# A change to a kernel

A Trainium2 kernel in raw Bass. Each change is traced through the code before it is run; then its result is given, and at the end why.

## The inputs

From the reference program:

~~~python
kernel_name = 'mk_seq_preln_d4_jaxref_r8_61da82'
~~~

The reference program's inputs, by name, type and shape:

~~~text
L0_attn_x: float32 [4, 512, 128]
L0_attn_Wq: float32 [128, 128]
L0_attn_Wk: float32 [128, 128]
L0_attn_Wv: float32 [256, 128]
L0_attn_Wg: float32 [256, 128]
L0_attn_Wgk1: float32 [32, 128]
L0_attn_Wgk2: float32 [128, 32]
L0_attn_bgk2: float32 [128]
L0_attn_Wout: float32 [128, 256]
L0_attn_rms_w: float32 [64]
L0_ffn_w_gate: float32 [16, 128]
L0_ffn_w1_e: float32 [16, 64, 128]
L0_ffn_w3_e: float32 [16, 64, 128]
L0_ffn_w2_e: float32 [16, 128, 64]
L0_ffn_w1_s: float32 [128, 128]
L0_ffn_w3_s: float32 [128, 128]
L0_ffn_w2_s: float32 [128, 128]
L1_attn_q_a: float32 [16, 128, 64]
L1_attn_q_b: float32 [16, 64, 8]
L1_attn_k_a: float32 [16, 128, 64]
L1_attn_k_b: float32 [16, 64, 8]
L1_attn_v_w: float32 [128, 128]
L1_attn_v_b: float32 [128]
L1_attn_o_w: float32 [128, 128]
L1_attn_o_b: float32 [128]
L1_ffn_up: float32 [8, 256, 128]
L1_ffn_gate: float32 [8, 256, 128]
L1_ffn_down: float32 [8, 128, 256]
L1_ffn_router: float32 [8, 128]
L1_ffn_w_up_s: float32 [256, 128]
L1_ffn_w_gate_s: float32 [256, 128]
L1_ffn_w_down_s: float32 [128, 256]
L2_attn_ln1_g: float32 [128]
L2_attn_ln1_b: float32 [128]
L2_attn_ln2_g: float32 [128]
L2_attn_ln2_b: float32 [128]
L2_attn_ca_sub_w: float32 [2, 384, 128]
L2_attn_ca_Wl_w: float32 [1, 2]
L2_attn_ca_W_w: float32 [384, 128]
L2_attn_ca_B_w: float32 [384, 128]
L2_attn_ca_sub_b: float32 [2, 384]
L2_attn_ca_Wl_b: float32 [1, 2]
L2_attn_ca_W_b: float32 [384]
L2_attn_ca_B_b: float32 [384]
L2_attn_cp_sub_w: float32 [2, 128, 128]
L2_attn_cp_Wl_w: float32 [1, 2]
L2_attn_cp_W_w: float32 [128, 128]
L2_attn_cp_B_w: float32 [128, 128]
L2_attn_cp_sub_b: float32 [2, 128]
L2_attn_cp_Wl_b: float32 [1, 2]
L2_attn_cp_W_b: float32 [128]
L2_attn_cp_B_b: float32 [128]
L2_attn_cf_sub_w: float32 [2, 512, 128]
L2_attn_cf_Wl_w: float32 [1, 2]
L2_attn_cf_W_w: float32 [512, 128]
L2_attn_cf_B_w: float32 [512, 128]
L2_attn_cf_sub_b: float32 [2, 512]
L2_attn_cf_Wl_b: float32 [1, 2]
L2_attn_cf_W_b: float32 [512]
L2_attn_cf_B_b: float32 [512]
L2_attn_cm_sub_w: float32 [2, 128, 512]
L2_attn_cm_Wl_w: float32 [1, 2]
L2_attn_cm_W_w: float32 [128, 512]
L2_attn_cm_B_w: float32 [128, 512]
L2_attn_cm_sub_b: float32 [2, 128]
L2_attn_cm_Wl_b: float32 [1, 2]
L2_attn_cm_W_b: float32 [128]
L2_attn_cm_B_b: float32 [128]
L2_ffn_w1_w: float32 [512, 128]
L2_ffn_w1_s: float32 [512]
L2_ffn_w2_w: float32 [512, 128]
L2_ffn_w2_s: float32 [512]
L2_ffn_h1_w: float32 [512, 512]
L2_ffn_h1_s: float32 [512]
L2_ffn_h2_w: float32 [512, 512]
L2_ffn_h2_s: float32 [512]
L2_ffn_w3_w: float32 [128, 512]
L2_ffn_w3_s: float32 [128]
L3_attn_Wq: float32 [1024, 128]
L3_attn_bq: float32 [1024]
L3_attn_Wk: float32 [1024, 128]
L3_attn_bk: float32 [1024]
L3_attn_Wv: float32 [1024, 128]
L3_attn_bv: float32 [1024]
L3_attn_Wo: float32 [128, 1024]
L3_attn_bo: float32 [128]
L3_ffn_wg: float32 [128, 8]
L3_ffn_w1: float32 [8, 128, 512]
L3_ffn_b1: float32 [8, 512]
L3_ffn_w2: float32 [8, 512, 128]
L3_ffn_b2: float32 [8, 128]
~~~

## The kernel

This version passes the check below. Parts that the changes do not touch are left out, as marked.

~~~python
from contextlib import ExitStack
import concourse.bass as bass
from concourse import mybir
import numpy as np
STAGES = (0, 1, 2, 3, 4, 5, 6, 7)
ALU = mybir.AluOpType
ACT = mybir.ActivationFunctionType
AX = mybir.AxisListType
F32 = mybir.dt.float32
F32R = mybir.dt.float32r
BF16 = mybir.dt.bfloat16
U32 = mybir.dt.uint32
P = 128
B, S, D = 4, 512, 128
# ... lines 15 to 36 left out
    def wait(self, n=None):
# ... lines 38 to 43 left out
class Shared:
    def __init__(self, nc, ctx, weights, extra):
        self.nc, self.weights, self.extra = nc, weights, extra
        self.x = ctx.enter_context(nc.sbuf_tensor("x_resid", [P, NT, D], F32))
# ... lines 48 to 56 left out
        if 3 in weights:
            self.fields_cleared = ctx.enter_context(nc.semaphore("fields_cleared"))
            self.sorted_put = ctx.enter_context(nc.semaphore("sorted_rows_put"))
            self.sorted_stored = ctx.enter_context(nc.semaphore("sorted_y_stored"))
# ... lines 61 to 106 left out
class LayerNorm:
# ... lines 108 to 150 left out
    def scaled(self, dve, c):
        dve.wait_ge(self.s_rstd, c + 1)
        if c >= 2 and self.keep is None:
            dve.wait_ge(self.s_T, c - 1)
        for i in range(TPC):
            t = c * TPC + i
            self.sh.nc.vector.tensor_scalar(self.xn_tile(c, i), self.src[:, t, :], self.mv[:, t, 0:1],
                                            self.rstd[:, t:t + 1], ALU.subtract, ALU.mult).then_inc(self.s_xn, 1)
# ... lines 159 to 188 left out
    def copied(self, act, c, ps=None):
        nc = self.sh.nc
        act.wait_ge(self.s_T, c + 1)
        dst, ps = self.sh.xnT[:, c * S:(c + 1) * S], self.ps[c % 2][:, :] if ps is None else ps
        if self.split and self.affine:
            nc.scalar.activation(self.hi[:, c * S:(c + 1) * S], ps, ACT.Identity, bias=self.affine[1],
                                 scale=self.affine[0]).then_inc(self.s_hi, 1)
        elif self.split:
            nc.scalar.copy(self.hi[:, c * S:(c + 1) * S], ps).then_inc(self.s_hi, 1)
        if self.affine:
            last = nc.scalar.activation(dst, ps, ACT.Identity, bias=self.affine[1], scale=self.affine[0])
        else:
            last = nc.scalar.copy(dst, ps)
        last.then_inc(self.ready, 1)
# ... lines 203 to 210 left out
    def scalar(self, act):
        for c in range(B):
            self.copied(act, c)
# ... lines 214 to 220 left out
    def scalar(self, which=None):
# ... lines 222 to 228 left out
def ranks(nc, st, rank, s, before, gt, eq, parts=(0, 1, 2)):
# ... lines 230 to 252 left out
def gated_linear_attention(sh, stage, heads=4, dk=32, dv=64, rank=32, gate_norm=32.0, rms_eps=1e-5):
# ... lines 254 to 259 left out
    with ExitStack() as ctx:
# ... lines 261 to 265 left out
        ln = LayerNorm(sh, ctx, tag, [ps_o[:, 0, :], ps_o[:, 1, :]])
# ... lines 267 to 300 left out
        s_y, s_x = sem("y_ready"), sem("x_updated")
# ... lines 302 to 336 left out
        def emptied(job):
# ... lines 338 to 344 left out
            return [({"gk": s_gk, "z": s_z, "b": s_bs, "kd": s_kd, "y": s_x}[what], c + 1 + sum(job[2:]))]
# ... lines 346 to 417 left out
        def _(pe):
# ... lines 419 to 534 left out
            def project_out(c):
# ... lines 536 to 542 left out
                last.then_inc(s_y, 1)
# ... lines 544 to 549 left out
            def project_half(k):
# ... lines 551 to 557 left out
                last.then_inc(s_y, 1)
# ... lines 559 to 591 left out
        def _(act):
# ... lines 593 to 661 left out
            def turned_o(c):
                act.wait_ge(s_ogT, c + 1)
                if c:
                    act.wait_ge(s_y, c)
                for k in range(2):
                    nc.scalar.copy(ogT[:, k, :], ps_o[:, k, :]).then_inc(s_ogTs, 1)
            def turned_half(k):
                act.wait_ge(s_ogT, B + k)
                if k == 0:
                    act.wait_ge(s_y, B - 1)
# ... lines 672 to 674 left out
            ln.copied(act, 0)
            project(0)
            ln.copied(act, 1)
# ... lines 678 to 684 left out
            ln.copied(act, 2)
            ln.copied(act, 3)
# ... lines 687 to 714 left out
        def _(dve):
# ... lines 716 to 745 left out
            def scaled(c, levels):
                q, k = qT[:, c % 2, :], kT[:, c % 2, :]
                for n in levels:
                    dve.wait_ge(s_fac, c * NF + n + 1)
                    if n == 0:
                        dve.wait_ge(s_qk, (c + 1) * 2)
                        dve.wait_ge(s_qx[c % 2], (c // 2 + 1) * heads * 16)
                        if c == 0:
                            dve.wait_ge(s_cleared, 3)
                    if c and n <= FAR:
                        dve.wait_ge(s_round, ROUNDS * (c - 1) + 2)
                    if c and n > FAR:
                        dve.wait_ge(s_round, ROUNDS * (c - 1) + 2 + n - FAR)
                    m = GLA_LEVELS[n]
                    f = blocks(fac[:, n, :], m)
                    last = nc.vector.tensor_tensor(blocks(zkq[:, n, :], m)[:, :, 0:m], f[:, :, 0:m], blocks(k, m)[:, :, 0:m],
                                                   MUL)
                    if n < FAR:
                        last = nc.vector.tensor_tensor(blocks(zkq[:, n, :], m)[:, :, m:], f[:, :, m:], blocks(q, m)[:, :, m:],
                                                       MUL)
                    else:
                        last = nc.vector.tensor_tensor(
                            zq[:, n - FAR, :, :].rearrange("p h (n u) -> p h n u", u=m),
                            f[:, :, m:].unsqueeze(1).broadcast_to([P, heads, S // (2 * m), m]),
                            qx[:, c % 2, :, :].rearrange("p h (n u) -> p h n u", u=2 * m)[:, :, :, m:], MUL)
                    last.then_inc(s_zkq, 1)
# ... lines 772 to 847 left out
            def residual(c):
                dve.wait_ge(s_y, c + 1)
                nc.vector.tensor_tensor(sh.x[:, tiles(c), :], sh.x[:, tiles(c), :],
                                        odd_bank("y", c).rearrange("p (t d) -> p t d", t=TPC), ADD).then_inc(s_x, 1)
# ... lines 852 to 869 left out
            def residual_half(k):
                dve.wait_ge(s_y, B + k)
                ts = slice((B - 1) * TPC + k * TPC // 2, (B - 1) * TPC + (k + 1) * TPC // 2)
                nc.vector.tensor_tensor(sh.x[:, ts, :], sh.x[:, ts, :],
                                        odd_bank("y", B - 1, k).rearrange("p (t d) -> p t d", t=TPC)[:, two(k), :],
                                        ADD).then_inc(s_x, 1)
            ln.stats_of(dve, 0)
            ln.scaled(dve, 0)
# ... lines 878 to 880 left out
            ln.scaled(dve, 1)
# ... lines 882 to 885 left out
            for c in range(2, B):
                ln.scaled(dve, c)
            values(0)
            near_first(0)
            scaled(0, range(2))
            gate_input(1)
            scaled(0, range(2, NL))
            scaled_all(0)
            log_decay(1)
            for c in range(B):
# ... lines 896 to 900 left out
                if c + 1 < B:
                    scaled(c + 1, range(3))
                if c + 2 < B:
                    gate_input(c + 2)
                if c + 1 < B:
                    scaled(c + 1, range(3, NL))
# ... lines 907 to 925 left out
def route_groups(nc, st, part, s, comb, before, gt, eq, small, groups=4, top_groups=2, top=4):
# ... lines 927 to 962 left out
def routed_ffn(sh, stage, n_exp, f_exp, f_shared, score_func, route, part_steps):
# ... lines 964 to 970 left out
    with ExitStack() as ctx:
# ... lines 972 to 980 left out
        ln = LayerNorm(sh, ctx, tag, [ps_comb[0], ps_yT], split=True)
# ... lines 982 to 999 left out
        before = sb("before", [P, n_exp, n_exp], BF16)
# ... lines 1001 to 1009 left out
        s_down, s_yT, s_turned, s_x = sem("down_done"), sem("yT_copied"), sem("y_turned"), sem("x_updated")
# ... lines 1011 to 1057 left out
        def _(pe):
# ... lines 1059 to 1090 left out
            def turn_parts(c):
# ... lines 1092 to 1094 left out
                if c >= 2:
                    pe.wait_ge(s_x, c - 1)
# ... lines 1097 to 1140 left out
        def _(act):
            act.wait_ge(sh.wsem[stage], 16)
            split.scalar(range(2))
            ln.copied(act, 0)
# ... lines 1145 to 1147 left out
            for later in range(1, B):
                ln.copied(act, later)
# ... lines 1150 to 1179 left out
        def _(dve):
            nc.vector.memset(parts_wide[:, :, :], 0.0).then_inc(s_zero, 1)
            def route_part(c, part):
                st = Steps(dve, s_route, c * route_steps + sum(part_steps[:part]), part_steps[part])
                if part < n_parts - 1:
                    route(nc, st, part, scores[:, tiles(c), :], comb[:, :, :], before, gt, eq, small)
                else:
                    split3(nc.vector, st, [parts[:, :, k, :] for k in range(3)], comb[:, :, :],
                           [rest[:, k, :, :] for k in range(2)])
                st.end()
            def update(c):
                dve.wait_ge(s_turned, c + 1)
                nc.vector.tensor_tensor(sh.x[:, tiles(c), :], sh.x[:, tiles(c), :],
                                        ps_route[:, :].rearrange("p (t d) -> p t d", t=TPC), ALU.add).then_inc(s_x, 1)
            ln.stats_of(dve, 0)
            ln.stats_of(dve, 1)
            ln.scaled(dve, 0)
            ln.stats_of(dve, 2)
            ln.scaled(dve, 1)
            dve.wait_ge(s_pick, 4)
            nc.vector.tensor_copy(sel[:, :, :].rearrange("p u f -> p (u f)").rearrange("p (e f) -> p e f", e=n_exp),
                                  pick[:, :].unsqueeze(2).broadcast_to([P, n_exp, f_exp])).then_inc(s_sel, 1)
            ln.low_part(dve, 0)
            ln.stats_of(dve, 3)
            dve.wait_ge(s_zero, 1)
            dve.wait_ge(s_before, 2)
            dve.wait_ge(s_scores, 1)
            for part in range(n_parts):
                route_part(0, part)
                if part < 2:
                    ln.scaled(dve, 2 + part)
            for n in range(total):
                c, u = divmod(n, units)
                dve.wait_ge(s_silu, n + 1)
                if n >= DEEP:
                    dve.wait_ge(s_lo, n - DEEP + 1)
                if u < n_shared:
                    nc.vector.tensor_tensor(hidden[:, n % DEEP, :], silu[:, n % 2, :], ps_up[n % 2][:, :],
                                            ALU.mult).then_inc(s_hidden, 1)
                else:
                    nc.vector.tensor_tensor(gated[:, n % 2, :], silu[:, n % 2, :], ps_up[n % 2][:, :],
                                            ALU.mult).then_inc(s_gated, 1)
                    dve.wait_ge(s_gated, gated_before(n) + 1)
                    nc.vector.tensor_tensor(hidden[:, n % DEEP, :], gated[:, n % 2, :], ps_comb[n % 2][:, :],
                                            ALU.mult).then_inc(s_hidden, 1)
                if c == 0 and units - B + 1 <= u:
                    ln.low_part(dve, u - units + B)
                if c + 1 < B and 1 <= u <= n_parts:
                    if n == 1:
                        dve.wait_ge(s_scores, 2)
                    dve.wait_ge(s_partsT, c + 1)
                    route_part(c + 1, u - 1)
                if u == LAG + 1 and c >= 1:
                    update(c - 1)
            update(B - 1)
def sorted_ffn(sh, stage, n_exp=8, f_exp=256, f_shared=256):
    nc, w, tag = sh.nc, sh.w(stage), f"s{stage}"
# ... lines 1237 to 1242 stand in the diff
        sem = lambda m: sh.sem(f"{tag}_{m}")
        bank = lambda m: ctx.enter_context(nc.psum_tensor(f"{tag}_ps_{m}", [P, S], F32))
        ps_t = [bank(f"turned{i}") for i in range(2)]
        ps_gu = [bank(f"gate_up{i}") for i in range(2)]
        ps_h = [bank(f"hidden{i}") for i in range(2)]
        ps_route, ps_y = bank("route"), bank("y")
        ps_out = [ps_route, ps_y]
        xn = sb("xn", [P, NT, D + 1])
        ln = LayerNorm(sh, ctx, tag, ps_t, keep=xn[:, :, 0:D])
        ones, tri = sb("ones", [P, P], BF16), sb("tri", [P, P], BF16)
        before = sb("before", [P, n_exp, n_exp])
        AT_RUN, AT_LIMIT = n_exp, 2 * n_exp
        AT_J = AT_LIMIT + n_exp * NT
        AT_ROW = AT_J + J
        AT_SPARE = AT_ROW + J
        AT_TOKEN = AT_SPARE + J
        numbers_i = sb("numbers_int", [P, AT_TOKEN + NT], mybir.dt.int32)
        numbers = sb("numbers", [P, AT_TOKEN])
        top, best = sb("top", [P, TPC]), sb("best", [P, TPC])
        val = sb("val", [P, TPC, n_exp])
        chosen = sb("chosen", [P, NT, n_exp], BF16)
        slot_of, picked = sb("slot_of", [P, TPC, n_exp]), sb("picked", [P, TPC, n_exp])
        where, idx = sb("where", [P, NT]), sb("idx", [P, NT], U32)
        filled, n_tiles = sb("filled", [P, n_exp, NT]), sb("n_tiles", [P, n_exp])
        ahead, first = sb("ahead", [P, n_exp, n_exp]), sb("first_tile", [P, n_exp])
        step = sb("row_step", [P, n_exp])
        past, moved = sb("past", [P, J, n_exp - 1]), sb("moved", [P, J, n_exp - 1])
        table, table_i = sb("table", [P, 2, J]), sb("table_int", [P, 2, J], mybir.dt.int32)
        silu_s, hid_s = sb("shared_silu", [P, n_sh, S]), sb("shared_hidden", [P, 2, n_sh, S])
        rows, rowsT = sb("rows", [P, RING, D + 1]), sb("rowsT", [P, 3, P])
        place_i = sb("place_int", [P, J], U32)
        silu_e, hid_e = sb("silu", [P, 2, f_exp]), sb("hidden", [P, 2, f_exp])
        hidT = sb("hiddenT", [P, 2, f_exp])
        y = sb("y", [P, J, D])
        back = sb("back", [P, NT, D])
        run = numbers[:, AT_RUN:AT_LIMIT]
        s_const, s_before, s_int, s_number = sem("constants_made"), sem("before_made"), sem("numbers_made"), sem("numbers_ready")
        s_route = sem("route_steps")
        s_logits, s_chosen, s_count = sem("logits_ready"), sem("choices_ready"), sem("counts_ready")
        s_idx, s_table, s_put = sem("idx_ready"), sem("table_ready"), sh.sorted_put
        s_up, s_silu, s_hid = sem("shared_gate_up_ready"), sem("shared_silu_ready"), sem("shared_hidden_ready")
        s_sdown, s_x = sem("shared_down_done"), sem("x_updated")
        s_rows = [sem(f"rows_loaded{i}") for i in range(RING)]
        s_turn, s_rowsT, s_gu = sem("rows_transposed"), sem("rowsT_ready"), sem("gate_up_ready")
        s_esilu, s_hide, s_hturn, s_hidT = sem("silu_ready"), sem("hidden_ready"), sem("hidden_transposed"), sem("hiddenT_ready")
        s_down, s_y, s_placed, s_out = sem("down_done"), sem("y_ready"), sem("places_ready"), sh.sorted_stored
        s_back = [sem(f"rows_back{c}") for c in range(B)]
        block = ctx.enter_context(nc.Block())
        def ps_logits(c):
            return ps_t[c % 2][:, 0:n_each].rearrange("p (t e) -> p t e", t=TPC)
        def ps_count(c):
            return (ps_y, ps_route)[c % 2][:, 0:n_each + n_exp]
        @block.sync
        def _(sp):
            sh.load_next(sp, stage)
            sp.wait_ge(s_table, 1)
# ... lines 1299 to 1302 left out
            for j in range(J):
# ... lines 1304 to 1307 left out
            sp.wait_ge(s_out, 16 * J)
# ... lines 1309 to 1311 left out
        @block.gpsimd
        def _(pool):
            part = lambda at, n: numbers_i[:, at:at + n]
            nc.gpsimd.iota(part(0, n_exp), pattern=[[-1, n_exp]], base=n_exp, channel_multiplier=0).then_inc(s_int, 1)
            nc.gpsimd.iota(part(AT_RUN, n_exp), pattern=[[T, n_exp]], base=0, channel_multiplier=0).then_inc(s_int, 1)
            nc.gpsimd.iota(part(AT_TOKEN, NT), pattern=[[P, NT]], base=0, channel_multiplier=1).then_inc(s_int, 1)
            ln.rstd_of(pool, 0)
            nc.gpsimd.iota(part(AT_LIMIT, n_exp * NT), pattern=[[T, n_exp], [P, NT]], base=0,
                           channel_multiplier=0).then_inc(s_int, 1)
            nc.gpsimd.iota(part(AT_J, J), pattern=[[1, J]], base=0, channel_multiplier=0).then_inc(s_int, 1)
            nc.gpsimd.iota(part(AT_ROW, J), pattern=[[P, J]], base=0, channel_multiplier=0).then_inc(s_int, 1)
            nc.gpsimd.iota(part(AT_SPARE, J), pattern=[[P, J]], base=T, channel_multiplier=1).then_inc(s_int, 1)
            nc.gpsimd.memset(ones[:, :], 1.0).then_inc(s_const, 1)
            nc.gpsimd.memset(tri[:, :], 1.0).then_inc(s_const, 1)
            ln.rstd_of(pool, 1)
            pool.wait_ge(s_const, 2)
            nc.gpsimd.affine_select(out=tri[:, :], in_=tri[:, :], compare_op=ALU.is_gt, fill=0.0, base=0,
                                    pattern=[[1, P]], channel_multiplier=-1).then_inc(s_const, 1)
            ln.rstd_of(pool, 2)
            make_before(nc, pool, before, n_exp, s_before)
            ln.rstd_of(pool, 3)
            pool.wait_ge(sh.fields_cleared, 16 * SORT_CLEARS)
            for c in range(B):
                pool.wait_ge(s_idx, c + 1)
                for t in range(c * TPC, (c + 1) * TPC):
                    nc.gpsimd.indirect_dma_start(sh.by_expert, bass.IndirectOffsetOnAxis(ap=idx[:, t:t + 1], axis=0),
                                                 xn[:, t, :], None).then_inc(s_put, 16)
            for j in range(J):
                pool.wait_ge(s_placed, j + 1)
                pool.wait_ge(s_y, j + 1)
                nc.gpsimd.indirect_dma_start(sh.by_token, bass.IndirectOffsetOnAxis(ap=place_i[:, j:j + 1], axis=0),
                                             y[:, j, :], None).then_inc(s_out, 16)
        @block.tensor
        def _(pe):
            pe.wait_ge(sh.wsem[stage], 16)
            def logits(c):
                pe.wait_ge(ln.ready, c + 1)
                for i in range(TPC):
                    at = (c * TPC + i) * P
                    last = nc.tensor.matmul(ps_logits(c)[:, i, :], sh.xnT[:, at:at + P], w["router"], start=True, stop=True)
                last.then_inc(s_logits, 1)
            def count(c):
                pe.wait_ge(s_chosen, c + 1)
                if c == 0:
                    pe.wait_ge(s_const, 3)
                if c >= 2:
                    pe.wait_ge(s_idx, c - 1)
                ps, n = ps_count(c), n_each
                flat = chosen[:, tiles(c), :].rearrange("p t e -> p (t e)")
                nc.tensor.matmul(ps[:, 0:n], tri[:, :], flat, start=True, stop=False, skip_group_check=True)
                for i in range(1, TPC):
                    nc.tensor.matmul(ps[:, i * n_exp:n], ones[:, :], flat[:, 0:n - i * n_exp], start=False,
                                     stop=(i == TPC - 1), skip_group_check=True)
                for i in range(TPC):
                    last = nc.tensor.matmul(ps[:, n:n + n_exp], ones[:, :], flat[:, i * n_exp:(i + 1) * n_exp],
                                            start=(i == 0), stop=(i == TPC - 1), skip_group_check=True)
# ... lines 1368 to 1381 stand in the diff
                                                w["down"][:, f * P:(f + 1) * P], start=(f == 0 and i == 0),
                                                stop=(f == n_sh - 1), skip_group_check=True)
                last.then_inc(s_sdown, 1)
            for c in range(2):
# ... lines 1386 to 1409 stand in the diff
                table_i[0:1, 0, :], engines=[mybir.EngineType.PE], min_val=0, max_val=(n_exp - 1) * WIDE,
                skip_runtime_bounds_check_because="each is the number of experts that lie before, times their width")
            def turn(j):
                pe.wait_ge(s_rows[j % RING], 16 * (j // RING + 1))
                pe.wait_ge(*((s_rowsT, j - 1) if j >= 2 else (s_chosen, B)))
# ... lines 1415 to 1421 stand in the diff
                pe.wait_ge(s_hide, j + 1)
                if j >= 2:
                    pe.wait_ge(s_hidT, j - 1)
                for f in range(n_f):
                    last = nc.tensor.transpose(ps_h[j % 2][:, f * P:(f + 1) * P], hid_e[:, j % 2, f * P:(f + 1) * P],
                                               sh.ident[:, :])
                last.then_inc(s_hturn, 1)
            def down(j):
                pe.wait_ge(s_hidT, j + 1)
# ... lines 1431 to 1437 stand in the diff
                                            w_f[:, bass.ds(at[j], D)], start=(f == 0), stop=(f == n_f - 1))
                last.then_inc(s_down, 1)
            turn(0)
            turn(1)
            for j in range(J + 2):
                if j < J:
                    gate_up(j)
                if j + 2 < J:
                    turn(j + 2)
                if j >= 2:
# ... lines 1448 to 1453 stand in the diff
                act.wait_ge(s_up, c * n_sh + f + 1)
                nc.scalar.activation(silu_s[:, f, :], (ps_gu, ps_h)[f][0][:, :], ACT.Silu).then_inc(s_silu, 1)
            def take_rows(j):
                act.wait_ge(s_turn, j + 1)
# ... lines 1458 to 1470 stand in the diff
            take_rows(1)
            for j in range(J + 2):
                if j < J:
                    act.wait_ge(s_gu, j + 1)
                    nc.scalar.activation(silu_e[:, j % 2, :], ps_gu[j % 2][:, 0:f_exp], ACT.Silu).then_inc(s_esilu, 1)
                if j + 2 < J:
                    take_rows(j + 2)
# ... lines 1478 to 1483 stand in the diff
            wide = lambda a: a.unsqueeze(2).broadcast_to([P, a.shape[1], n_exp])
            every = lambda a, n: a.unsqueeze(1).broadcast_to([P, n] + list(a.shape[1:]))
            desc, limit = numbers[:, 0:n_exp], numbers[:, AT_LIMIT:AT_J].rearrange("p (e t) -> p e t", e=n_exp)
            of_j, row_j, spare = numbers[:, AT_J:AT_ROW], numbers[:, AT_ROW:AT_SPARE], numbers[:, AT_SPARE:]
            def choose(c):
                dve.wait_ge(s_logits, c + 1)
                st.then(nc.vector.tensor_reduce(top[:, :], ps_logits(c), AX.X, ALU.max))
                st.then(nc.vector.tensor_tensor(val[:, :, :], ps_logits(c), wide(top[:, :]), ALU.is_equal))
                st.then(nc.vector.tensor_tensor(val[:, :, :], val[:, :, :], every(desc, TPC), ALU.mult))
                st.then(nc.vector.tensor_reduce(best[:, :], val[:, :, :], AX.X, ALU.max))
                nc.vector.tensor_tensor(chosen[:, tiles(c), :], val[:, :, :], wide(best[:, :]),
                                        ALU.is_equal).then_inc(s_chosen, 1)
            def give_slots(c):
                dve.wait_ge(s_count, c + 1)
                within = ps_count(c)[:, 0:n_each].rearrange("p (t e) -> p t e", t=TPC)
                st.then(nc.vector.tensor_tensor(slot_of[:, :, :], within, every(run, TPC), ALU.add))
                st.did(nc.vector.tensor_tensor(picked[:, :, :], slot_of[:, :, :], chosen[:, tiles(c), :], ALU.mult))
                nc.vector.tensor_tensor(run, run, ps_count(c)[:, n_each:], ALU.add).then_inc(s_number, 1)
                st.wait()
                st.then(nc.vector.tensor_reduce(where[:, tiles(c)], picked[:, :, :], AX.X, ALU.add))
                nc.vector.tensor_copy(idx[:, tiles(c)], where[:, tiles(c)]).then_inc(s_idx, 1)
                dve.wait_ge(s_number, 3 + c)
            def tables():
                st.then(nc.vector.tensor_tensor(filled[:, :, :], run.unsqueeze(2).broadcast_to([P, n_exp, NT]), limit,
                                                ALU.is_gt))
                st.then(nc.vector.tensor_reduce(n_tiles[:, :], filled[:, :, :], AX.X, ALU.add))
                dve.wait_ge(s_before, 2)
                st.then(nc.vector.tensor_tensor(ahead[:, :, :], every(n_tiles[:, :], n_exp), before[:, :, :], ALU.mult))
                st.did(nc.vector.tensor_scalar(step[:, :], n_tiles[:, :], float(-P), float(T), ALU.mult, ALU.add))
                st.then(nc.vector.tensor_reduce(first[:, :], ahead[:, :, :], AX.X, ALU.add))
                st.then(nc.vector.tensor_tensor(past[:, :, :], every(first[:, 1:], J),
                                                of_j.unsqueeze(2).broadcast_to([P, J, n_exp - 1]), ALU.is_le))
                st.did(nc.vector.tensor_tensor(moved[:, :, :], past[:, :, :], every(step[:, 0:n_exp - 1], J), ALU.mult))
                st.then(nc.vector.tensor_reduce(table[:, 0, :], past[:, :, :], AX.X, ALU.add))
                st.did(nc.vector.tensor_scalar(table[:, 0, :], table[:, 0, :], float(WIDE), None, ALU.mult))
                st.then(nc.vector.tensor_reduce(table[:, 1, :], moved[:, :, :], AX.X, ALU.add))
                st.end()
                nc.vector.tensor_tensor(table[:, 1, :], table[:, 1, :], row_j, ALU.add).then_inc(s_number, 1)
                dve.wait_ge(s_number, 3 + B)
                nc.vector.tensor_copy(table_i[:, :, :], table[:, :, :]).then_inc(s_table, 1)
            def shared_hidden(c, f):
                dve.wait_ge(s_silu, c * n_sh + f + 1)
                if c >= 2:
                    dve.wait_ge(s_sdown, c - 1)
                nc.vector.tensor_tensor(hid_s[:, c % 2, f, :], silu_s[:, f, :], (ps_gu, ps_h)[f][1][:, :],
                                        ALU.mult).then_inc(s_hid, 1)
            def add_shared(c):
                dve.wait_ge(s_sdown, c + 1)
                nc.vector.tensor_tensor(sh.x[:, tiles(c), :], sh.x[:, tiles(c), :],
                                        ps_y[:, :].rearrange("p (t d) -> p t d", t=TPC), ALU.add).then_inc(s_x, 1)
            ln.stats_of(dve, 0)
            ln.stats_of(dve, 1)
            ln.scaled(dve, 0)
            ln.stats_of(dve, 2)
            ln.scaled(dve, 1)
            ln.stats_of(dve, 3)
            dve.wait_ge(s_int, 7)
            nc.vector.tensor_copy(numbers[:, :], numbers_i[:, 0:AT_TOKEN]).then_inc(s_number, 1)
            nc.vector.tensor_copy(xn[:, :, D], numbers_i[:, AT_TOKEN:]).then_inc(s_number, 1)
            dve.wait_ge(s_number, 2)
# ... lines 1544 to 1566 stand in the diff
                    dve.wait_ge(s_rows[j % RING], 16 * (j // RING + 1))
                    nc.vector.tensor_tensor(place_i[:, j:j + 1], rows[:, j % RING, D:D + 1], spare[:, j:j + 1],
                                            ALU.min).then_inc(s_placed, 1)
                    dve.wait_ge(s_esilu, j + 1)
                    if j >= 2:
                        dve.wait_ge(s_hturn, j - 1)
                    nc.vector.tensor_tensor(hid_e[:, j % 2, :], silu_e[:, j % 2, :], ps_gu[j % 2][:, f_exp:],
                                            ALU.mult).then_inc(s_hide, 1)
                if j >= 1:
                    dve.wait_ge(s_hturn, j)
# ... lines 1577 to 1582 stand in the diff
                                        ALU.add).then_inc(s_x, 1)
def ternary_ffn(sh, stage, hid=512):
    nc, w, tag = sh.nc, sh.w(stage), f"s{stage}"
    n = hid // P
    with ExitStack() as ctx:
        sb = lambda m, shape, dt=F32: ctx.enter_context(nc.sbuf_tensor(f"{tag}_{m}", shape, dt))
        sem = lambda m: sh.sem(f"{tag}_{m}")
        bank = lambda m, shape=(P, S): ctx.enter_context(nc.psum_tensor(f"{tag}_{m}", list(shape), F32))
        ps_a = [bank(f"a{i}") for i in range(2)]
        ps_b = [bank(f"b{i}") for i in range(2)]
        ps_y = [bank(f"y{i}", (P, TPC, D)) for i in range(2)]
        ps_t = [bank(f"t{i}") for i in range(2)]
        ln = LayerNorm(sh, ctx, tag, ps_t, split=True)
        wt = [w[name].rearrange("p (k o) -> p k o", k=n) for name in ("h1", "h2")]
        split = SplitWeights(sh, ctx, tag, [w["w1"], w["w2"]] + [m[:, k, :] for m in wt for k in range(n)])
        silu = sb("silu", [P, 2, S])
        h0 = sb("h0", [P, n, S])
        h1 = sb("h1", [P, n, S])
        h2 = sb("h2", [P, n, S])
        w3s = sb("w3_scaled", [P, n, D])
        s_w3 = sem("w3_scaled_done")
        s_up, s_silu, s_h0 = sem("gate_up_ready"), sem("silu_ready"), sem("h0_ready")
        s_p1, s_h1, s_p2, s_h2 = sem("h1_summed"), sem("h1_ready"), sem("h2_summed"), sem("h2_ready")
        hi, lo = ([sb(f"h{i}_{m}", [P, n, S], F32R) for i in range(2)] for m in ("hi", "lo"))
        s_hi, s_lo = ([sem(f"h{i}_{m}_ready") for i in range(2)] for m in ("hi", "lo"))
        s_y, s_x = sem("y_summed"), sem("x_updated")
        clear = 7 in sh.weights
        if clear:
            empty = sb("empty_slots", [P, SLOTS7 // P, D + 1])
            empty_i = sb("empty_int", [P, SLOTS7 // P], mybir.dt.int32)
        s_empty = sem("empty_slots_made")
        block = ctx.enter_context(nc.Block())
        @block.sync
        def _(sp):
            sh.load_next(sp, stage)
            if clear:
                sp.wait_ge(s_empty, 3)
                sp.dma_start(sh.disp[0:SLOTS7].rearrange("(p r) d -> p r d", p=P), empty[:, :, :]).then_inc(
                    sh.slots_cleared, 16)
                sp.dma_start(sh.outs[0:2 * T].rearrange("(p r) d -> p r d", p=P), empty[:, :, 0:D]).then_inc(
                    sh.slots_cleared, 16)
                sp.wait_ge(sh.slots_cleared, 32)
        @block.gpsimd
        def _(pool):
            ln.rstd_of(pool, 0)
            split.gpsimd(pool, range(2 + n))
            for c in range(B):
                if c == 2 and clear:
                    nc.gpsimd.iota(empty_i[:, :], pattern=[[1, SLOTS7 // P]], base=T,
                                   channel_multiplier=SLOTS7 // P).then_inc(s_empty, 1)
                    nc.gpsimd.memset(empty[:, :, 0:D], 0.0).then_inc(s_empty, 1)
                    pool.wait_ge(s_empty, 2)
                    nc.gpsimd.tensor_copy(empty[:, :, D], empty_i[:, :]).then_inc(s_empty, 1)
                if c + 1 < B:
                    ln.rstd_of(pool, c + 1)
                for i, h in enumerate((h0, h1)):
                    if c == 0 and i == 1:
# ... lines 1640 to 1645 left out
        def _(pe):
            pe.sem_inc(s_p1, 1)
            pe.sem_inc(s_y, 1)
# ... lines 1649 to 1651 left out
            for c in range(B):
# ... lines 1653 to 1688 left out
                pe.wait_ge(s_x, 1 + c)
# ... lines 1690 to 1695 left out
                last.then_inc(s_y, 1)
        @block.scalar
        def _(act):
            act.wait_ge(sh.wsem[stage], 16)
            split.scalar(range(2))
            ln.copied(act, 0)
            split.scalar(range(2, 2 + n))
            for c in range(B):
# ... lines 1704 to 1707 left out
                if c + 1 < B:
                    ln.copied(act, c + 1)
                if c == 0:
                    split.scalar(range(2 + n, 2 + 2 * n))
                for s_sum, first, ps, out, scale, s_out in ((s_p1, 1, ps_a, h1, w["h1_s"], s_h1),
                                                            (s_p2, 0, ps_b, h2, w["h2_s"], s_h2)):
                    for f in range(n):
                        act.wait_ge(s_sum, first + c * n + f + 1)
                        if s_out is s_h2 and f == 0:
                            act.wait_ge(s_y, 1 + c)
# ... lines 1718 to 1720 left out
        def _(dve):
            dve.sem_inc(s_h0, 1)
            dve.sem_inc(s_x, 1)
            ln.stats_of(dve, 0)
            ln.scaled(dve, 0)
# ... lines 1726 to 1733 left out
            for c in range(B):
                for f in range(n):
# ... lines 1736 to 1743 left out
                    if f == 0 and c + 1 < B:
                        ln.scaled(dve, c + 1)
# ... lines 1746 to 1752 left out
                dve.wait_ge(s_y, 1 + c + 1)
                nc.vector.tensor_tensor(sh.x[:, tiles(c), :], sh.x[:, tiles(c), :], ps_y[0][:, :, :],
                                        ALU.add).then_inc(s_x, 1)
# ... lines 1756 to 1784 left out
def causal_plan():
    plan, total = [], B * QUADS
    for q in range(-3, total + 4):
        for name, lag, part in TEMPLATE:
# ... lines 1789 to 1793 left out
            elif name in ("v", "v_done") and g == 0 or name in ("oT", "oT_done", "y", "y_done") and g == QUADS - 1:
                plan.append((name, c))
            elif name not in ("v", "v_done", "oT", "oT_done", "y", "y_done"):
                plan.append((name, q - lag))
    return plan
def causal_attention(sh, stage, ctx, ln, probs, p1, p2, po, pm, wst, qk_bias, s_wst, wv, wo, v_bias, o_bias, scale,
# ... lines 1800 to 1825 left out
    s_oT, s_oTs, s_y, s_x = sem("o_transposed"), sem("oT_in_sbuf"), sem("y_ready"), sem("x_updated")
# ... lines 1827 to 1831 left out
    def emptied(item):
# ... lines 1833 to 1835 left out
        return {"maxT": s_sub, "v": s_v32, "oT": s_oTs, "y": s_x}[what], n + 1
# ... lines 1837 to 1842 left out
    def _(pool):
# ... lines 1844 to 1863 left out
        for q in range(B * QUADS):
            for r in range(EXPS):
# ... lines 1866 to 1869 left out
                elif r < 4:
# ... lines 1871 to 1877 left out
        if hs is not None:
            for c in range(B):
                ts = slice(c * TPC, (c + 1) * TPC)
                pool.wait_ge(s_x, c + 1)
                nc.gpsimd.tensor_tensor(sh.x[:, ts, :], sh.x[:, ts, :], hs[:, ts, :], ALU.add)
    @block.tensor
    def _(pe):
# ... lines 1885 to 1965 left out
        def project_out(item):
# ... lines 1967 to 1971 left out
            last.then_inc(s_y, 1)
        for item in plan:
            if item[0] in ("q", "k"):
                project(item)
            elif item[0] == "v":
                pe.wait_ge(s_ones, 2)
                values(item)
            elif item[0] == "max":
                scores_for_max(*item[1:])
            elif item[0] == "maxT":
                max_transposes(item)
            elif item[0] == "exp":
                scores_less_max(*item[1:])
            elif item[0] == "pv":
                pv(*item[1:])
            elif item[0] == "turn":
                turn(item[1])
            elif item[0] == "oT":
                turn_out(item)
            elif item[0] == "y":
                project_out(item)
    @block.scalar
    def _(act):
        before_scalar(act)
        act.wait_ge(s_setup, SETUP)
        for item in plan:
# ... lines 1998 to 2007 left out
            elif item[0] == "exp_done":
# ... lines 2009 to 2022 left out
            elif item[0] == "pv_done":
                act.wait_ge(s_pv, item[1] + 1)
                nc.scalar.copy(oq[:, :], po[:, :]).then_inc(s_oq, 1)
            elif item[0] == "oT_done":
# ... lines 2027 to 2029 left out
    def _(dve):
# ... lines 2031 to 2058 left out
        for item in plan:
# ... lines 2060 to 2066 left out
            elif item[0] == "v_done":
# ... lines 2068 to 2075 left out
            elif item[0] == "max":
# ... lines 2077 to 2088 left out
            elif item[0] == "less":
# ... lines 2090 to 2093 left out
            elif item[0] == "norm":
# ... lines 2095 to 2105 left out
            elif item[0] == "y_done":
                d = item[1]
                dve.wait_ge(s_y, d + 1)
                dve.wait_ge(s_bias, d + 1)
                ts = slice(d * TPC, (d + 1) * TPC)
                nc.vector.tensor_tensor(resid[:, ts, :], resid[:, ts, :],
                                        pm[:, :].rearrange("p (t d) -> p t d", t=TPC), ALU.add).then_inc(s_x, 1)
# ... lines 2113 to 2123 left out
        ln = LayerNorm(sh, ctx, tag, p1, split=True)
# ... lines 2125 to 2164 left out
def generated_attention(sh, stage):
    nc, w, tag = sh.nc, sh.w(stage), f"s{stage}"
    width = sum(n for _, n in L2_SEGMENTS)
    with ExitStack() as ctx:
# ... lines 2169 to 2178 left out
        ln = LayerNorm(sh, ctx, tag, p1, src=sh.hs, affine=(w["ln1_g"], w["ln1_b"]), split=True)
# ... lines 2180 to 2190 left out
        def params_vector(dve):
# ... lines 2192 to 2195 left out
            for c in range(2):
                ln.scaled(dve, c)
# ... lines 2198 to 2203 left out
            ln.scaled(dve, 2)
# ... lines 2205 to 2209 left out
            ln.scaled(dve, 3)
            dve.wait_ge(s_gen, 2)
        def tanh_scalar(act):
# ... lines 2213 to 2222 left out
            ln.copied(act, 0)
# ... lines 2224 to 2227 left out
            for c in range(1, B):
                ln.copied(act, c)
# ... lines 2230 to 2261 left out
def generated_mlp(sh, stage, hid=512):
# ... lines 2263 to 2265 left out
    with ExitStack() as ctx:
# ... lines 2267 to 2272 left out
        ln = LayerNorm(sh, ctx, tag, ps_t, src=sh.hs, affine=(w["ln2_g"], w["ln2_b"]))
        h = sb("h", [P, 4, S])
        s_h, s_gelu, s_y, s_x, s_bias = (sem("h_summed"), sem("h_ready"), sem("y_summed"), sem("x_updated"),
# ... lines 2276 to 2287 left out
        def _(pe):
            pe.sem_inc(s_y, 1)
            ln.turned(pe, 0)
            for c in range(B):
# ... lines 2292 to 2298 left out
                pe.wait_ge(s_x, 1 + c)
# ... lines 2300 to 2305 left out
                last.then_inc(s_y, 1)
        @block.scalar
        def _(act):
            act.sem_inc(s_gelu, 4)
            ln.copied(act, 0)
            for c in range(B):
                for f in range(n):
                    act.wait_ge(s_h, c * n + f + 1)
                    if f == 0:
                        act.wait_ge(s_y, 1 + c)
                    nc.scalar.activation(h[:, f, :], ps_h[f][:, :], ACT.Gelu_apprx_tanh,
                                         bias=gen["cf_b"][:, f:f + 1]).then_inc(s_gelu, 1)
                    if f == 1 and c + 1 < B:
                        ln.copied(act, c + 1)
        @block.vector
        def _(dve):
            dve.sem_inc(s_x, 1)
            ln.stats_of(dve, 0)
            for c in range(B):
                if c + 1 < B:
                    ln.stats_of(dve, c + 1)
                ln.scaled(dve, c)
            for c in range(B):
                dve.wait_ge(s_bias, c + 1)
                dve.wait_ge(s_y, 1 + c + 1)
                nc.vector.tensor_tensor(sh.x[:, tiles(c), :], sh.x[:, tiles(c), :], ps_y[0][:, :, :],
                                        ALU.add).then_inc(s_x, 1)
# ... lines 2333 to 2338 left out
def full_plan(pairs):
    total = B * pairs
    v_of = {2: (0, 1), 3: (2, 3), 4: (4,), 5: (5,), 6: (6,), 7: (7,)}
    plan = [("stats", 0), ("scaled", 0), ("ln", 0), ("proj", 0, 0), ("proj", 0, 1), ("max", 0, 0), ("max", 0, 1)]
    plan += [("proj", 1, 0), ("max", 0, 2), ("proj", 1, 1), ("max", 0, 3), ("v", 0, 0), ("maxT", 0), ("max", 1, 0)]
    plan += [("v", 0, 1), ("max", 1, 1)]
    for g in range(total + 1):
# ... lines 2346 to 2354 left out
        plan += [("stats", c + 1)] * (more and n == 0) + [("scaled", c + 1)] * (more and n == 1)
# ... lines 2356 to 2362 left out
def full_attention(sh, stage, heads=16, dh=64):
# ... lines 2364 to 2367 left out
    with ExitStack() as ctx:
# ... lines 2369 to 2375 left out
        ln = LayerNorm(sh, ctx, tag)
# ... lines 2377 to 2401 left out
        s_y, s_x, s_bias = sem("y_summed"), sem("x_updated"), sem("o_bias_added")
# ... lines 2403 to 2409 left out
        def emptied(item):
# ... lines 2411 to 2419 left out
            return s_x, TPC * item[1] + item[2] + 1
# ... lines 2421 to 2470 left out
        def _(pe):
# ... lines 2472 to 2481 left out
            for item in plan:
# ... lines 2483 to 2485 left out
                elif what == "proj":
# ... lines 2487 to 2494 left out
                elif what == "v":
# ... lines 2496 to 2503 left out
                elif what == "max":
# ... lines 2505 to 2516 left out
                elif what == "maxT":
# ... lines 2518 to 2522 left out
                elif what == "sc":
# ... lines 2524 to 2540 left out
                elif what == "pv":
# ... lines 2542 to 2556 left out
                elif what == "sum":
# ... lines 2558 to 2567 left out
                elif what == "out":
# ... lines 2569 to 2574 left out
                    last.then_inc(s_y, 1)
        @block.scalar
        def _(act):
# ... lines 2578 to 2581 left out
            for item in plan:
# ... lines 2583 to 2587 left out
                elif what == "proj":
# ... lines 2589 to 2593 left out
                elif what == "maxT":
# ... lines 2595 to 2602 left out
                elif what == "v":
# ... lines 2604 to 2609 left out
                elif what == "sc":
# ... lines 2611 to 2617 left out
        def _(dve):
            for item in plan:
# ... lines 2620 to 2622 left out
                elif what == "ln":
# ... lines 2624 to 2627 left out
                elif what == "scaled":
# ... lines 2629 to 2631 left out
                    ln.scaled(dve, item[1])
# ... lines 2633 to 2641 left out
                elif what == "proj":
# ... lines 2643 to 2649 left out
                elif what == "max":
# ... lines 2651 to 2657 left out
                elif what == "recip":
# ... lines 2659 to 2664 left out
                elif what == "norm":
# ... lines 2666 to 2669 left out
                    if c and n == 0:
                        dve.wait_ge(s_y, TPC * c)
                    nc.vector.tensor_tensor(oT[:, n, :], po, recip[:, :], ALU.mult).then_inc(s_norm, 1)
                elif what == "out":
                    _, c, i = item
                    t = c * TPC + i
                    dve.wait_ge(s_y, t + 1)
                    dve.wait_ge(s_bias, c + 1)
                    nc.vector.tensor_tensor(sh.x[:, t, :], sh.x[:, t, :], pj[fills[item] % 2][:, 0:D],
                                            ALU.add).then_inc(s_x, 1)
def dispatched_ffn(sh, stage, n_exp=8, hid=512, top=2):
# ... lines 2681 to 2687 left out
    with ExitStack() as ctx:
# ... lines 2689 to 2699 left out
        ln = LayerNorm(sh, ctx, tag, ps_t, keep=xn[:, :, 0:D])
# ... lines 2701 to 2709 left out
        before = sb("before", [P, n_exp, n_exp])
# ... lines 2711 to 2742 left out
        s_route, s_idx, s_second = sem("route_steps"), sem("first_idx_ready"), sem("second_idx_ready")
        s_put, s_rows, s_turn, s_rowsT = sem("rows_put"), [sem(f"rows_loaded{i}") for i in range(3)], sem("rows_transposed"), sem("rowsT_ready")
        s_up, s_hidden, s_down, s_y = sem("up_done"), sem("hidden_ready"), sem("down_done"), sem("y_ready")
        s_out, s_x = [sem(f"y_stored{i}") for i in range(2)], sem("x_steps")
# ... lines 2747 to 2770 left out
        def _(pool):
# ... lines 2772 to 2789 left out
            for c in range(B):
                pool.wait_ge(s_idx, c + 1)
# ... lines 2792 to 2796 left out
            for e in range(n_exp):
                pool.wait_ge(s_placed, e + 1)
                pool.wait_ge(s_y, e + 1)
# ... lines 2800 to 2803 left out
        def _(pe):
# ... lines 2805 to 2814 left out
            def count(c):
# ... lines 2816 to 2818 left out
                if c >= 2:
                    pe.wait_ge(s_idx, c - 1)
# ... lines 2821 to 2852 left out
            def down(e):
                pe.wait_ge(s_hidden, (e + 1) * n_up)
                if e >= 2:
                    pe.wait_ge(s_y, e - 1)
# ... lines 2857 to 2874 left out
        def _(act):
            act.wait_ge(sh.wsem[stage], 16)
            for c in range(B):
                ln.copied(act, c)
# ... lines 2879 to 2894 left out
        def _(dve):
# ... lines 2896 to 2930 left out
            def give_slots(c):
# ... lines 2932 to 2937 left out
                keep(ts, 0).then_inc(s_idx, 1)
# ... lines 2939 to 2943 left out
            ln.scaled(dve, 0)
# ... lines 2945 to 2953 left out
            ln.scaled(dve, 1)
# ... lines 2955 to 2957 left out
            for c in range(B):
# ... lines 2959 to 2961 left out
                if c + 2 < B:
                    ln.scaled(dve, c + 2)
# ... lines 2964 to 2988 left out
            for e in range(n_exp):
# ... lines 2990 to 2995 left out
                nc.vector.tensor_tensor(y[:, e % 2, :, :], ps_y[e % 2][:, :].rearrange("p (t d) -> p t d", t=n_slot),
                                        b2[:, e * D:(e + 1) * D].unsqueeze(1).broadcast_to([P, n_slot, D]),
                                        ALU.add).then_inc(s_y, 1)
            at.end()
            for n, u in enumerate(g * GROUP + i for g in groups for i in range(GROUP)):
                if u % GROUP == 0:
                    dve.wait_ge(s_back[u // GROUP], 16)
                if u >= NT:
                    dve.wait_ge(s_x, n - GROUP + 1)
                nc.vector.scalar_tensor_tensor(out=sh.x[:, u % NT, :], in0=back[:, u, :], scalar=gate[:, u:u + 1],
                                               in1=sh.x[:, u % NT, :], op0=ALU.mult, op1=ALU.add).then_inc(s_x, 1)
ROUTE_DISPATCH_STEPS = 96
def program(nc, x_in, weights, extra, out):
    with ExitStack() as ctx:
        sh = Shared(nc, ctx, weights, extra)
        sem = lambda n: ctx.enter_context(nc.semaphore(n))
        s_x, s_zero, s_id, s_half, s_out = (sem("x_loaded"), sem("ident_cleared"), sem("ident_made"),
                                            sem("mhalf_made"), sem("x_stored"))
        with nc.Block() as block:
            @block.sync
            def _(sp):
                for c in range(B):
                    sp.dma_start(sh.x[:, c * TPC:(c + 1) * TPC, :],
                                 x_in[c].rearrange("(t p) d -> p t d", p=P)).then_inc(s_x, 16)
                sh.load_weights(sp, list(weights)[0])
                sp.wait_ge(s_x, 16 * B)
# ... lines 3022 to 3143 left out
~~~

## The check

Each version is built for the chip and then run in the instruction-level simulator with its race detector on. The run must end, and the outputs must be finite and agree with the reference within bounds. A version can fail by a data race, a semaphore race, a deadlock, NaN or inf, wrong values, a read of memory that it has not written, or a refusal by the build. The simulator fills memory that was never written with NaN and refuses most reads of bytes that still belong to an earlier tile.

## Change 1, to the kernel above

~~~diff
--- before.py
+++ after.py
@@ -1237,6 +1237,7 @@
     n_f, n_sh = f_exp // P, f_shared // P
     assert n_f == 2 and n_sh == 2
     J, WIDE, RING = SORT_TILES, 3 * f_exp, 6
+    EARLY = B - 1
     n_each = n_exp * TPC
     with ExitStack() as ctx:
         sb = lambda m, shape, dt=F32: ctx.enter_context(nc.sbuf_tensor(f"{tag}_{m}", shape, dt))
@@ -1368,14 +1369,19 @@
                 last.then_inc(s_count, 1)
             def shared_up(c, f):
                 pe.wait_ge(ln.ready, c + 1)
-                if c:
+                if c == EARLY:
+                    pe.wait_ge(*((s_hide, J), (s_hidT, J))[f])
+                elif c:
                     pe.wait_ge(s_hid, (c - 1) * n_sh + f + 1)
                 for m, ps in zip(("gate", "up"), (ps_gu, ps_h)[f]):
                     last = nc.tensor.matmul(ps[:, :], w[m][:, f * P:(f + 1) * P], sh.xnT[:, cols(c)], start=True, stop=True)
                 last.then_inc(s_up, 1)
             def shared_down(c):
                 pe.wait_ge(s_hid, (c + 1) * n_sh)
-                pe.wait_ge(*((s_x, c) if c else (s_idx, B - 1)))
+                if c == EARLY:
+                    pe.wait_ge(s_y, J - 1)
+                else:
+                    pe.wait_ge(*((s_x, c) if c else (s_idx, B - 1)))
                 for i in range(TPC):
                     for f in range(n_sh):
                         last = nc.tensor.matmul(ps_y[:, i * P:(i + 1) * P], hid_s[:, c % 2, f, i * P:(i + 1) * P],
@@ -1386,24 +1392,21 @@
                 ln.turned(pe, c)
                 logits(c)
             count(0)
-            shared_up(0, 0)
             pe.wait_ge(s_chosen, 1)
             ln.turned(pe, 2)
             logits(2)
             count(1)
-            shared_up(0, 1)
             pe.wait_ge(s_chosen, 2)
             ln.turned(pe, 3)
             logits(3)
             count(2)
-            shared_up(1, 0)
+            for f in range(n_sh):
+                shared_up(0, f)
             count(3)
-            shared_down(0)
-            shared_up(1, 1)
-            shared_down(1)
-            for c in range(2, B):
-                for f in range(n_sh):
-                    shared_up(c, f)
+            for c in range(EARLY):
+                if c + 1 < EARLY:
+                    for f in range(n_sh):
+                        shared_up(c + 1, f)
                 shared_down(c)
             pe.wait_ge(s_table, 1)
             _, at = nc.values_load_multi_w_load_instructions(
@@ -1415,7 +1418,7 @@
                 nc.tensor.transpose(ps_t[j % 2][:, 0:P], rows[:, j % RING, 0:D], sh.ident[:, :]).then_inc(s_turn, 1)
             def gate_up(j):
                 pe.wait_ge(s_rowsT, j + 1)
-                pe.wait_ge(*((s_hide, j - 1) if j >= 2 else (s_hid, B * n_sh)))
+                pe.wait_ge(*((s_hide, j - 1) if j >= 2 else (s_hid, EARLY * n_sh)))
                 nc.tensor.matmul(ps_gu[j % 2][:, :], rowsT[:, j % 3, :], w["experts"][:, bass.ds(at[j], 2 * f_exp)],
                                  start=True, stop=True).then_inc(s_gu, 1)
             def turn_hidden(j):
@@ -1431,7 +1434,7 @@
                 if j >= 2:
                     pe.wait_ge(s_y, j - 1)
                 else:
-                    pe.wait_ge(*((s_idx, B), (s_x, B))[j])
+                    pe.wait_ge(*((s_idx, B), (s_x, EARLY))[j])
                 for f in range(n_f):
                     w_f = w["experts"][:, 2 * f_exp + f * P:]
                     last = nc.tensor.matmul(ps_out[j % 2][:, 0:D], hidT[:, j % 2, f * P:(f + 1) * P],
@@ -1448,6 +1451,12 @@
                     down(j - 2)
                 if 1 <= j <= J:
                     turn_hidden(j - 1)
+            for c in range(EARLY, B):
+                for f in range(n_sh):
+                    shared_up(c, f)
+                if c > EARLY:
+                    shared_down(c - 1)
+            shared_down(B - 1)
         @block.scalar
         def _(act):
             def shared_silu(c, f):
@@ -1458,13 +1467,9 @@
                 if j >= 3:
                     act.wait_ge(s_gu, j - 2)
                 nc.scalar.copy(rowsT[:, j % 3, :], ps_t[j % 2][:, 0:P]).then_inc(s_rowsT, 1)
-            ln.copied(act, 0)
-            ln.copied(act, 1)
-            shared_silu(0, 0)
-            ln.copied(act, 2)
-            shared_silu(0, 1)
-            ln.copied(act, 3)
-            for c in range(1, B):
+            for c in range(B):
+                ln.copied(act, c)
+            for c in range(EARLY):
                 for f in range(n_sh):
                     shared_silu(c, f)
             take_rows(0)
@@ -1478,6 +1483,9 @@
                 if j >= 2:
                     act.wait_ge(s_down, j - 1)
                     nc.scalar.copy(y[:, j - 2, :], ps_out[j % 2][:, 0:D]).then_inc(s_y, 1)
+            for c in range(EARLY, B):
+                for f in range(n_sh):
+                    shared_silu(c, f)
         @block.vector
         def _(dve):
             st = Steps(dve, s_route, 0, B * 7 + 10)
@@ -1544,23 +1552,20 @@
             choose(0)
             ln.scaled(dve, 2)
             give_slots(0)
+            ln.scaled(dve, 3)
             choose(1)
-            shared_hidden(0, 0)
-            ln.scaled(dve, 3)
             give_slots(1)
             choose(2)
-            shared_hidden(0, 1)
             give_slots(2)
             choose(3)
+            for f in range(n_sh):
+                shared_hidden(0, f)
             give_slots(3)
             tables()
-            for f in range(n_sh):
-                shared_hidden(1, f)
-            add_shared(0)
-            add_shared(1)
-            for c in range(2, B):
-                for f in range(n_sh):
-                    shared_hidden(c, f)
+            for c in range(EARLY):
+                if c + 1 < EARLY:
+                    for f in range(n_sh):
+                        shared_hidden(c + 1, f)
                 add_shared(c)
             for j in range(J + 1):
                 if j < J:
@@ -1577,6 +1582,13 @@
                     if j >= 3:
                         dve.wait_ge(s_down, j - 2)
                     nc.vector.tensor_copy(hidT[:, (j - 1) % 2, :], ps_h[(j - 1) % 2][:, 0:f_exp]).then_inc(s_hidT, 1)
+            for c in range(EARLY, B):
+                for f in range(n_sh):
+                    shared_hidden(c, f)
+                if c > EARLY:
+                    add_shared(c - 1)
+            add_shared(B - 1)
+            dve.wait_ge(s_x, B)
             for c in range(B):
                 dve.wait_ge(s_back[c], 16)
                 nc.vector.tensor_tensor(sh.x[:, tiles(c), :], sh.x[:, tiles(c), :], back[:, tiles(c), :],
~~~

### Trace

1. Hunks in order.
- `EARLY = B - 1` = 3, a Python number.
- `shared_up`: for c = 3 the wait becomes `s_hide >= J` (f = 0, banks ps_gu[0], ps_gu[1]) or `s_hidT >= J` (f = 1, banks ps_h[0], ps_h[1]).
- `shared_down`: for c = 3 the wait is `s_y >= J - 1` (bank ps_y).
- PE prologue: both ups of chunk 0 move between count(2) and count(3); then chunks 0 to 2 only.
- `gate_up` for j < 2 waits `s_hid >= 6` (was 8); `down(1)` waits `s_x >= 3` (was 4).
- PE tail: chunk 3 follows the expert loop.
- ACT: all `copied` first, silu of chunks 0 to 2, expert loop, silu of chunk 3.
- DVE: `scaled(3)` earlier, `shared_hidden(0, f)` after choose(3), chunk 3 after the expert loop, new `dve.wait_ge(s_x, B)`.

2. PE prologue against DVE. Can it lock? PE does turned/logits 0 and 1, then count(0), which wants s_chosen 1. DVE choose(0) needs s_logits 1, which is met. DVE then runs scaled(2) and give_slots(0), which waits s_count 1, supplied by count(0). `scaled(3)` waits only s_rstd 4, because `keep` is set; the pool issues rstd_of(3) before its `fields_cleared` wait, and stats_of(3) is earlier on DVE. choose(1) needs s_logits 2, already issued. PE turned(2), logits(2), count(1) (s_chosen 2) follow; then turned(3), logits(3), and count(2), which waits s_chosen 3 and s_idx 1. choose(2) needs s_logits 3, which precedes count(1). There is no cycle this far.

3. ACT order. copied(3) waits s_T 4, and PE turned(3) comes before any shared_up. ACT therefore reaches shared_silu(0,0) without needing s_up earlier. PE issues up(0,0) and up(0,1) right after count(2). DVE choose(3) needs s_logits 4, then shared_hidden(0,0) needs s_silu 1. give_slots(3) needs s_count 4; count(3) wants s_chosen 4 and s_idx 2, both earlier on DVE. That closes.

4. Are the shared logits and turn banks still protected? ps_logits(c) and the turned tile share ps_t[c%2]. turned(2) is behind `pe.wait_ge(s_chosen, 1)` and turned(3) behind `s_chosen, 2`; both remain. Moving scaled(3) touches only xn, mv/rstd and `sh.x`, which it reads. The Steps total `B * 7 + 10` is unchanged: choose has 4 steps, give_slots 3, and tables is not altered.

5. Chunks 0 to 2, by hand.
- PE c = 0: up(1,0) waits s_hid 1, up(1,1) s_hid 2; down(0) waits s_hid 2 and s_idx 3. ps_y's previous content is count(2), read by give_slots(2), which raises s_idx to 3.
- PE c = 1: up(2,f) waits s_hid 3, 4; down(1) waits s_hid 4, s_x 1.
- PE c = 2: no up; down(2) waits s_hid 6, s_x 2.
- DVE: hidden(1,0), hidden(1,1), add(0); hidden(2,f) waits s_sdown 1, add(1); add(2) waits s_sdown 3.

down(0) does not need anything behind add(0), and of the downs hidden(2,f) needs only down(0). Sound.

6. gate_up(0) writes ps_gu[0] after s_hid 6, so silu(2,f) and hidden(2,f) have read all four of the ps_gu/ps_h banks; is 6 reachable before chunk 3? Yes, DVE issues those six before its loop. turn_hidden(0) follows in PE order, so it inherits that wait. down(0) writes ps_route after s_idx 4. down(1) writes ps_y after s_x 3, the last early reader being add_shared(2). The old value 4 would now hang, and the diff lowered it.

7. First late up. up(3,0) rewrites ps_gu[0] and ps_gu[1]. Readers are ACT's silu_e and DVE's hid_e multiply. The multiply for j = J-1 waits s_esilu J first, so s_hide J covers both engines and both banks. up(3,1) rewrites ps_h[0] and ps_h[1], read only by the hidT copy; DVE's `range(J + 1)` with `j >= 1` makes exactly J increments of s_hidT. The last turn_hidden is issued at PE trip j = J, before the tail, so neither wait blocks.

8. silu_s at chunk 3: up(3,f) no longer waits s_hid 5 or 6. Could silu(3,0) overwrite silu_s[0] under hidden(2,0)? PE has already passed `s_hid >= 6` in gate_up(0), and ACT waits s_up 7, incremented after it. Covered.

9. Late down. down(3) waits s_hid 8 and s_y J-1, and writes ps_y = ps_out[1]. Odd j use ps_y. SORT_TILES is left out; with J odd the last ps_y job is J-2, copied when s_y = J-1. With J even the last would be J-1, needing s_y J. Does that parity decide? s_hid 8 comes from hidden(3,1), which waited s_silu 8, and ACT issues silu(3,·) after every y copy. The Trainium skill's tensor engine page states that ACT is strict FIFO, so the y reads precede in either parity. The chain holds without the constant.

10. Accumulation bits. The late down starts `start=(f == 0 and i == 0)`, clearing bits over the whole ps_y bank, as the skill's PSUM page describes; i = 1..3 at f = 0 then overwrite and f = 1 adds. What the expert results left in columns 0:128 does not survive. Only one group is open in the bank.

11. Tail progress. PE: up(3,0), up(3,1), down(3). ACT: after y[J-1] (s_down J, issued on PE trip J+1), silu(3,0) waits s_up 7, silu(3,1) s_up 8. DVE: hidden(3,0) waits s_silu 7 and s_sdown 2, writing hid_s slot 1, last read by down(1). add(3) waits s_sdown 4. `c > EARLY` is never true in `range(3, 4)`, so down and add of chunk 3 occur exactly once. Totals are s_hid 8, s_sdown 4, and s_x 4 before the final adds.

12. Final adds read sh.x after add_shared on the same engine. The vector page warns that a same-engine read after write needs a semaphore; `dve.wait_ge(s_x, B)` supplies it for all four chunks. Nothing else increments s_x before that wait, so it is unambiguous.

13. Lifetime of late operands: sh.xnT columns of chunk 3 are written only by copied(3), and up(3) sees ln.ready 4. The gate/up/down weights are now read late, while `load_next` runs; `w["experts"]` of the same stage was read equally late. The body of load_next is left out. The row loads need s_table, which tables() raises before the shared loop, and SP and pool wait on nothing from chunk 3's shared work in the printed lines.

14. Weighing: no wait is unreachable and no bank is rewritten under a reader. The riskiest new access is down(3) writing ps_y with only `s_y >= J - 1`; `pe.wait_ge(s_hid, (c + 1) * n_sh)` = 8 closes it through ACT order. The forecast is a pass.

Verdict before the run: it passes the check (chance of passing: 91 in 100).

### Result

The version passed the check. It also gave the right result on a Trainium2 chip.

## Why change 1 passed

A near version failed with a data race:

~~~text
RaceCondition: Single-core race (core 0)
READ(x_resid) without proper synchronization with prior op WRITE(x_resid) which is DVE instruction #1361, but this READ is only synchronized with DVE instructions through #1360.
Prior Instruction I-8623 : DVE TensorTensor wait:S[s3_shared_down_done]>=4 out=[dt.float32@x_resid_set+1536:[[2048, 128], [1, 512]]] in=[dt.float32@x_resid_set+1536:[[2048, 128], [1, 512]], dt.float32@s3_ps_y_set:[[512, 128], [1, 512]]] op=AluOpType.add  update:S[s3_x_updated]++1
[cut]
~~~

From that version to this one:

~~~diff
--- before.py
+++ after.py
@@ -1589,4 +1589,5 @@
                     add_shared(c - 1)
             add_shared(B - 1)
+            dve.wait_ge(s_x, B)
             for c in range(B):
                 dve.wait_ge(s_back[c], 16)
~~~

Moving chunk 3's shared add behind the expert loop puts `add_shared(B - 1)` directly before the final adds, which read and write `sh.x` again on the same engine. In the kernel before the change `down(1)` waited `s_x` at B. The expert output, its store and the reload counted by `s_back` therefore came after all four shared adds. The change issues chunk 3's add behind the expert loop and lowers that wait to `EARLY` = 3, so `s_back` no longer orders chunk 3.

What orders it now is `dve.wait_ge(s_x, B)`, since the fourth increment of `s_x` is chunk 3's add.

The near version differs only by that line. Its message names the prior write as the DVE add that waits `s3_shared_down_done` >= 4, on `x_resid` at offset 1536 = 3 × 512, which is chunk 3. The read is synchronized only through #1360, one short of #1361. The message does not name the reader; it is likely the `back` add for c = 3.

The rule comes from the message and from the skill's VectorE page: program order and the DRAIN do not make a same-engine read after write safe.

The trace in hindsight. The forecast was right. Step 12 decided it: it names the same-engine read after write and the line that covers it, and the near version's race confirms this. Step 14 ranked `down(3)` on `ps_y` as riskiest, yet the run that failed points at the access of step 12. Step 6 saw the wait of `down(1)` fall from 4 to 3 but did not note that moving chunk 3's add behind the expert loop also removed the old ordering of that add before the final adds. Step 9 worked without `SORT_TILES`, which is left out, and step 13 without the body of `load_next` and the row loads. The pass settles both doubts for the simulator, and the chip run gave the right result. Step 6's hang with the old value 4 is not run.

To carry over. When an in-place add moves to just before another add on the same tensor and engine, check that a semaphore wait counts its increment, and whether a lowered wait elsewhere had been supplying that order through a longer chain.
